# Move the sum and difference step on the normalised columns from GpSimd to the Vector engine, and simplify the GpSimd loop and the waits around it

A Trainium2 kernel in raw Bass, reviewed for correctness before it was run.

## The reference

~~~python
import numpy as np
import jax
import jax.numpy as jnp
def _softmax(x, axis=-1):
    return jax.nn.softmax(x, axis=axis)
def _gelu(x):
    return jax.nn.gelu(x, approximate=True)
def _silu(x):
    return jax.nn.silu(x)
def _sigmoid(x):
    return jax.nn.sigmoid(x)
def _layernorm(x, axis=-1, eps=1e-05):
    m = jnp.mean(x, axis=axis, keepdims=True)
    v = jnp.var(x, axis=axis, keepdims=True)
    return (x - m) / jnp.sqrt(v + eps)
def _scatter_add(tgt, idx, src, axis=0):
    return tgt.at[idx].add(src)
def _segment_sum(src, seg, n):
    return jax.ops.segment_sum(src, seg, n)
kernel_name = 'mk_prb_d1_jaxref_r4_402321'
def setup_inputs(seed: int=0):
    np.random.seed(seed)
    _w = jnp.asarray
    def _L0_attn_setup():
        import jax, jax.numpy as jnp
        import numpy as np
        _A = np.array([[1, 1, 1, 0, 1, 1, 1, 0, 0, 0, 1, 1], [1, 1, 0, 1, 1, 1, 0, 0, 0, 1, 1, 0], [1, 0, 1, 1, 1, 0, 0, 0, 1, 1, 0, 1], [0, 1, 1, 1, 0, 0, 0, 1, 1, 0, 1, 1], [0, 0, 0, 0, 1, 1, 1, 1, 1, 1, 1, 1], [1, 1, 1, 1, 0, 0, 0, 0, 0, 0, 0, 0], [0, 0, 0, 0, 1, 1, 1, 1, 0, 0, 0, 0], [1, 1, 0, 0, 1, 1, 0, 0, 1, 1, 0, 0], [1, 0, 1, 0, 1, 0, 1, 0, 1, 0, 1, 0], [0, 1, 0, 1, 0, 1, 0, 1, 0, 1, 0, 1], [1, 0, 0, 1, 1, 0, 0, 1, 1, 0, 0, 1], [0, 1, 1, 0, 0, 1, 1, 0, 0, 1, 1, 0]], dtype=np.float32)
        _H = jnp.asarray(np.concatenate([_A.T, np.eye(12, dtype=np.float32)], axis=1))
        def _fractal_dimension(x):
            s = x.reshape(-1)
            sn = (s - s.min()) / (s.max() - s.min() + 1e-10)
            counts = []
            for sc in (2, 4, 8, 16, 32):
                blk = sn[:sc * sc]
                counts.append(jnp.maximum(jnp.sum(blk > blk.mean()).astype(jnp.float32), 1.0))
            lx = jnp.log(jnp.array([2.0, 4.0, 8.0, 16.0, 32.0], dtype=jnp.float32))
            ly = jnp.log(jnp.stack(counts))
            n = jnp.float32(5.0)
            num = n * jnp.sum(lx * ly) - jnp.sum(lx) * jnp.sum(ly)
            den = n * jnp.sum(lx * lx) - jnp.sum(lx) ** 2
            return jnp.clip(-num / den, 1.0, 2.0)
        def _wave_filter(D, d):
            k = jnp.fft.fftfreq(d).astype(jnp.float32)
            ka = jnp.abs(k) + 1e-08
            omega = 1.0 + 0.2 * D
            a = 1.0 + 0.5 * D
            b = 0.1 * D
            real = jnp.sin(omega * D + a * ka)
            phase = omega * D - ka + b * ka ** 2
            return real * jnp.exp(1j * phase)
        def _golay_correct(bits):
            syn = (bits @ _H.T > 0.5).astype(jnp.float32)
            w = syn.sum(-1)
            _, idx = jax.lax.top_k(syn, 3)
            take = (jnp.arange(3)[None, :] < jnp.minimum(w, 3.0)[:, None]).astype(jnp.float32)
            pattern = (jax.nn.one_hot(idx, 24, dtype=jnp.float32) * take[..., None]).sum(axis=1)
            do_fix = ((w > 0) & (w <= 3))[:, None]
            return jnp.where(do_fix, jnp.mod(bits + pattern, 2.0), bits)
        key = jax.random.key(seed)
        k1, k2, k3 = jax.random.split(key, 3)
        B, S, E = (8, 512, 256)
        x = jax.random.normal(k1, (B, S, E), dtype=jnp.float32)
        W_el = jax.random.normal(k2, (E, 24), dtype=jnp.float32) * 0.02
        b_el = jnp.zeros((24,), dtype=jnp.float32)
        W_le = jax.random.normal(k3, (24, E), dtype=jnp.float32) * 0.02
        b_le = jnp.zeros((E,), dtype=jnp.float32)
        return {'x': x, 'W_el': W_el, 'b_el': b_el, 'W_le': W_le, 'b_le': b_le}
    _L0_attn_in = _L0_attn_setup()
    def _L0_ffn_setup():
        import jax, jax.numpy as jnp
        import numpy as np
        N_EMBD = 256
        N_STATE = 1024
        key = jax.random.key(seed)
        k_x, k_w1, k_b1, k_w2, k_b2 = jax.random.split(key, 5)
        x = jax.random.normal(k_x, (4, 512, N_EMBD), dtype=jnp.float32)
        w1 = jax.random.normal(k_w1, (N_EMBD, N_STATE), dtype=jnp.float32) * (1.0 / np.sqrt(N_EMBD))
        b1 = jax.random.normal(k_b1, (N_STATE,), dtype=jnp.float32) * 0.02
        w2 = jax.random.normal(k_w2, (N_STATE, N_EMBD), dtype=jnp.float32) * (1.0 / np.sqrt(N_STATE))
        b2 = jax.random.normal(k_b2, (N_EMBD,), dtype=jnp.float32) * 0.02
        return {'x': x, 'w1': w1, 'b1': b1, 'w2': w2, 'b2': b2}
    _L0_ffn_in = _L0_ffn_setup()
    _d = {'L0_attn_x': _L0_attn_in['x'], 'L0_attn_W_el': _L0_attn_in['W_el'], 'L0_attn_b_el': _L0_attn_in['b_el'], 'L0_attn_W_le': _L0_attn_in['W_le'], 'L0_attn_b_le': _L0_attn_in['b_le'], 'L0_ffn_w1': _L0_ffn_in['w1'], 'L0_ffn_b1': _L0_ffn_in['b1'], 'L0_ffn_w2': _L0_ffn_in['w2'], 'L0_ffn_b2': _L0_ffn_in['b2']}
    _x0 = _d['L0_attn_x']
    _d['L0_attn_x'] = jax.random.normal(jax.random.fold_in(jax.random.key(seed), 1), (2, 4096, 256), dtype=_x0.dtype)
    del _x0
    return _d
def reference(L0_attn_x, L0_attn_W_el, L0_attn_b_el, L0_attn_W_le, L0_attn_b_le, L0_ffn_w1, L0_ffn_b1, L0_ffn_w2, L0_ffn_b2):
    def _L0_attn_ref(x, W_el, b_el, W_le, b_le):
        import jax, jax.numpy as jnp
        import numpy as np
        _A = np.array([[1, 1, 1, 0, 1, 1, 1, 0, 0, 0, 1, 1], [1, 1, 0, 1, 1, 1, 0, 0, 0, 1, 1, 0], [1, 0, 1, 1, 1, 0, 0, 0, 1, 1, 0, 1], [0, 1, 1, 1, 0, 0, 0, 1, 1, 0, 1, 1], [0, 0, 0, 0, 1, 1, 1, 1, 1, 1, 1, 1], [1, 1, 1, 1, 0, 0, 0, 0, 0, 0, 0, 0], [0, 0, 0, 0, 1, 1, 1, 1, 0, 0, 0, 0], [1, 1, 0, 0, 1, 1, 0, 0, 1, 1, 0, 0], [1, 0, 1, 0, 1, 0, 1, 0, 1, 0, 1, 0], [0, 1, 0, 1, 0, 1, 0, 1, 0, 1, 0, 1], [1, 0, 0, 1, 1, 0, 0, 1, 1, 0, 0, 1], [0, 1, 1, 0, 0, 1, 1, 0, 0, 1, 1, 0]], dtype=np.float32)
        _H = jnp.asarray(np.concatenate([_A.T, np.eye(12, dtype=np.float32)], axis=1))
        def _fractal_dimension(x):
            s = x.reshape(-1)
            sn = (s - s.min()) / (s.max() - s.min() + 1e-10)
            counts = []
            for sc in (2, 4, 8, 16, 32):
                blk = sn[:sc * sc]
                counts.append(jnp.maximum(jnp.sum(blk > blk.mean()).astype(jnp.float32), 1.0))
            lx = jnp.log(jnp.array([2.0, 4.0, 8.0, 16.0, 32.0], dtype=jnp.float32))
            ly = jnp.log(jnp.stack(counts))
            n = jnp.float32(5.0)
            num = n * jnp.sum(lx * ly) - jnp.sum(lx) * jnp.sum(ly)
            den = n * jnp.sum(lx * lx) - jnp.sum(lx) ** 2
            return jnp.clip(-num / den, 1.0, 2.0)
        def _wave_filter(D, d):
            k = jnp.fft.fftfreq(d).astype(jnp.float32)
            ka = jnp.abs(k) + 1e-08
            omega = 1.0 + 0.2 * D
            a = 1.0 + 0.5 * D
            b = 0.1 * D
            real = jnp.sin(omega * D + a * ka)
            phase = omega * D - ka + b * ka ** 2
            return real * jnp.exp(1j * phase)
        def _golay_correct(bits):
            syn = (bits @ _H.T > 0.5).astype(jnp.float32)
            w = syn.sum(-1)
            _, idx = jax.lax.top_k(syn, 3)
            take = (jnp.arange(3)[None, :] < jnp.minimum(w, 3.0)[:, None]).astype(jnp.float32)
            pattern = (jax.nn.one_hot(idx, 24, dtype=jnp.float32) * take[..., None]).sum(axis=1)
            do_fix = ((w > 0) & (w <= 3))[:, None]
            return jnp.where(do_fix, jnp.mod(bits + pattern, 2.0), bits)
        B, S, E = x.shape
        D = _fractal_dimension(x)
        filt = _wave_filter(D, E)
        x1 = jnp.fft.ifft(jnp.fft.fft(x, axis=-1) * filt, axis=-1).real.astype(x.dtype)
        lat = x1 @ W_el + b_el
        bits = (jax.nn.sigmoid(lat) > 0.5).astype(jnp.float32).reshape(B * S, 24)
        corrected = _golay_correct(bits).reshape(B, S, 24)
        return x1 + corrected @ W_le + b_le
    def _L0_ffn_ref(x, w1, b1, w2, b2):
        import jax, jax.numpy as jnp
        import numpy as np
        N_EMBD = 256
        N_STATE = 1024
        h = jax.nn.gelu(jnp.einsum('bse,eh->bsh', x, w1) + b1, approximate=False)
        return jnp.einsum('bsh,he->bse', h, w2) + b2
    x = L0_attn_x
    xn = _layernorm(x, axis=-1)
    x = x + _L0_attn_ref(xn, L0_attn_W_el, L0_attn_b_el, L0_attn_W_le, L0_attn_b_le) + _L0_ffn_ref(xn, L0_ffn_w1, L0_ffn_b1, L0_ffn_w2, L0_ffn_b2)
    return x
_drawn_inputs = setup_inputs
def setup_inputs(seed=0):
    import zlib
    import numpy as np
    out = dict(_drawn_inputs(seed))
    spreads = {'L0_attn_b_el': (0.0, 0.371), 'L0_attn_b_le': (0.0, 0.1)}
    factors = {'L0_ffn_b1': 7.17, 'L0_ffn_b2': 4.921}
    for name, (base, spread) in spreads.items():
        noise = np.random.default_rng([zlib.crc32(name.encode()), seed]).standard_normal(out[name].shape)
        drawn = base * np.exp(spread * noise) if base else spread * noise
        out[name] = jnp.asarray(drawn.astype(out[name].dtype))
    for name, factor in factors.items():
        out[name] = (out[name] * factor).astype(out[name].dtype)
    return out
~~~

## The kernel before

This version passed the check below.

Parts that the change does not touch are left out, as marked.

~~~python
import math
import struct
from contextlib import ExitStack
import concourse.bass as bass
from concourse import mybir
F32, F32R, BF16, U32 = mybir.dt.float32, mybir.dt.float32r, mybir.dt.bfloat16, mybir.dt.uint32
ALU = mybir.AluOpType
ACT = mybir.ActivationFunctionType
AX = mybir.AxisListType
P = 128
TOKENS, E, HID, LAT, SYN = 2 * 4096, 256, 1024, 24, 12
TILES = TOKENS // P
CT = 4
CTOK = CT * P
CHUNKS = TILES // CT
KB = E // P
MB = HID // P
HF = E // 2
HR = 4
BANK = 512
W1_PARTS = ((0, 2), (2, 4), (4, 6), (6, MB))
W1_LOADS = ((0, 2), (2, 4), (4, MB))
W2_PARTS = ((0, 2), (2, 4), (4, MB))
W2_LOADS = ((0, 4), (4, MB))
SCALES = (2, 4, 8, 16, 32)
NS = len(SCALES)
PREFIX = [s * s for s in SCALES]
FR = max(PREFIX) // E
FRE = FR * E // P
LN_EPS = 1e-5
SEG = 32
IDLE = 12
HALF = CT // 2
GTOK = HALF * P
HEAD = 1
GROUPS = 3
ROWS = GROUPS * SEG
LOOK = 4
LAST_PIECES = ((0, slice(0, CTOK)), (1, slice(0, GTOK)), (1, slice(GTOK, CTOK)))
SINE = [(-1.0) ** n / math.factorial(2 * n + 1) for n in range(8)]
PAIRS = len(SINE) // 2
COLS = 2 * KB
TOP_WORD = float(struct.unpack("<I", struct.pack("<f", 25.0))[0])
K_MASK = 0
K_CLOG = K_MASK + NS * FRE
K_NUM = K_CLOG + NS * FRE
K_INVN = K_NUM + FRE
K_C1 = K_INVN + NS
K_C2 = K_C1 + COLS
K_ODD = K_C2 + COLS
K_EVEN = K_ODD + PAIRS * COLS
K_WK = K_EVEN + PAIRS * COLS
K_END = K_WK + COLS
S_B1 = 0
S_BLE = S_B1 + MB
S_B2 = S_BLE + KB
S_WEL = S_B2 + KB
S_END = S_WEL + KB * LAT
def build(nc, x, xt, small, latent, w1, w2, ident, consts, basis, codes, out):
    ctx = ExitStack()
    with ctx:
        def sb(name, shape, dt):
            return ctx.enter_context(nc.sbuf_tensor(name, shape, dt))
        def ps(name, shape, dt):
            return ctx.enter_context(nc.psum_tensor(name, shape, dt))
        def sem(name):
            return ctx.enter_context(nc.semaphore(name))
# ... lines 68 to 70 left out
        xn0 = rows_sb[1][:, :, :].rearrange("p a (j e) -> p (a j) e", e=E)
        xc0 = rows_sb[0]
        xn = sb("xn", [P, KB, CTOK], F32)
        uv = sb("uv", [P, KB, CTOK], F32)
        xT_hi = [sb(f"xT_hi{i}", [P, KB, CTOK], F32R) for i in range(2)]
        xT_lo = [sb(f"xT_lo{i}", [P, KB, CTOK], F32R) for i in range(2)]
# ... lines 77 to 159 left out
        xn0_done, t0_done, t0_hi, t0_lo = sem("xn0_done"), sem("t0_done"), sem("t0_hi"), sem("t0_lo")
        fr_taken, xc0_made = sem("fr_taken"), sem("xc0_made")
        centred, scaled = sem("centred"), sem("scaled")
        t_hi, t_lo = sem("t_hi"), sem("t_lo")
        turned, u_hi, u_lo = sem("turned"), sem("u_hi"), sem("u_lo")
        up_done = sem("up_done")
        gelu_done, h_hi_done, h_lo_done = sem("gelu_done"), sem("h_hi_done"), sem("h_lo_done")
# ... lines 167 to 174 left out
        rows_dram = nc.dram_tensor("rows_dram", (2, 2, P * CT), F32, kind="Internal").ap()
        CW = CT * E
# ... lines 177 to 184 left out
        def part_of(loads, m0):
            return [n for n, (a, b) in enumerate(loads) if a <= m0 < b][0]
        last_out = out[(CHUNKS - 1) * P:CHUNKS * P, :].rearrange("p (k t) -> p k t", k=KB)
        block = ctx.enter_context(nc.Block())
        @block.sync
        def _(sp):
# ... lines 191 to 216 left out
            def spread_rows(c):
                par = c % 2
                sp.wait_ge(rstd_done, c + HEAD + 1)
                sp.wait_ge(mean_done, c)
                if c > 2:
# ... lines 222 to 225 left out
                if c > 2:
                    sp.wait_ge(scaled, c - 2)
                elif c == 2:
                    sp.wait_ge(turned, KB)
                else:
                    sp.wait_ge(t0_done, 2)
                sp.dma_start(rows_sb[par][:, :, :].rearrange("p a t -> p (a t)"),
# ... lines 233 to 246 left out
            spread_rows(1)
            load_x(2)
            load_xt(0)
            load_xt(2)
            load_xt(3)
            for c in range(1, CHUNKS - 1):
                if c + 2 < CHUNKS:
                    load_x(c + 2)
                spread_rows(c + 1)
                if c + 3 < CHUNKS:
                    load_xt(c + 3)
                sp.wait_ge(summed, KB * c)
                sp.dma_start(out[(c - 1) * P:c * P, :],
                             xt_sb[:, c - 1, :, :].rearrange("p k t -> p (k t)")).then_inc(stored, 16)
            sp.wait_ge(summed, KB * (CHUNKS - 1))
            sp.dma_start(out[(CHUNKS - 2) * P:(CHUNKS - 1) * P, :],
                         xt_sb[:, CHUNKS - 2, :, :].rearrange("p k t -> p (k t)")).then_inc(stored, 16)
            for n in (0, 2):
                k, tok = LAST_PIECES[n]
                sp.wait_ge(tail_out, n + 1)
                sp.dma_start(last_out[:, k, tok], xt_sb[:, CHUNKS - 1, k, tok]).then_inc(stored, 16)
            sp.wait_ge(stored, 16 * (CHUNKS - 1 + len(LAST_PIECES)))
        @block.gpsimd
        def _(pool):
            nc.gpsimd.memset(eps[:], LN_EPS).then_inc(pool_set, 1)
            nc.gpsimd.memset(minus_half[:], -0.5).then_inc(pool_set, 1)
            nc.gpsimd.memset(ones[:], 1.0).then_inc(pool_set, 1)
            nc.gpsimd.memset(cw[:].bitcast(F32), 0.0).then_inc(cw_set, 1)
            nc.gpsimd.memset(le3[:], 0.0).then_inc(le_set, 1)
            pool.wait_ge(pool_set, 3)
            links = [0]
            def then(ins):
                links[0] += 1
                ins.then_inc(pool_link, 1)
                pool.wait_ge(pool_link, links[0])
            def inverse_root(step, par, tiles=slice(0, CT), mean=True):
                pool.wait_ge(stat_done, step + 1)
                nc.gpsimd.tensor_tensor(var_eps[:, tiles], mv[par][:, tiles, 1], eps[:, tiles],
                                        ALU.add).then_inc(veps_done, 1)
                if mean:
                    nc.gpsimd.tensor_copy(row_nums[par][:, 0, tiles], mv[par][:, tiles, 0]).then_inc(mean_done, 1)
                pool.wait_ge(veps_done, step + 1)
                nc.gpsimd.tensor_tensor(row_nums[par][:, 1, tiles], var_eps[:, tiles], minus_half[:, tiles],
                                        ALU.pow).then_inc(rstd_done, 1)
            def turn(c, first=False):
                if first:
                    pool.wait_ge(xc0_made, 1)
                else:
                    pool.wait_ge(scaled, c)
                    pool.wait_ge(u_lo, c)
                columns = xc0 if first else xn
                for k, op in enumerate((ALU.add, ALU.subtract)):
                    nc.gpsimd.tensor_tensor(uv[:, k, :], columns[:, 0, :], columns[:, 1, :], op).then_inc(turned, 1)
            for g in range(2):
                inverse_root(g, 0, slice(g * HALF, (g + 1) * HALF), mean=False)
            inverse_root(1 + HEAD, 1)
            pool.wait_ge(angle_made, 1)
            wide = [P, PAIRS, COLS]
            t, s, s2, s4 = angle[:, :], powers[:, 0, :], powers[:, 1, :], powers[:, 2, :]
            odd = con[:, K_ODD:K_ODD + PAIRS * COLS].rearrange("p (n c) -> p n c", c=COLS)
            even = con[:, K_EVEN:K_EVEN + PAIRS * COLS].rearrange("p (n c) -> p n c", c=COLS)
            then(nc.gpsimd.tensor_tensor(s, t, t, ALU.mult))
            nc.gpsimd.tensor_tensor(s2, s, s, ALU.mult)
            then(nc.gpsimd.tensor_tensor(quads[:], odd, s.unsqueeze(1).broadcast_to(wide), ALU.mult))
            nc.gpsimd.tensor_tensor(s4, s2, s2, ALU.mult)
            then(nc.gpsimd.tensor_tensor(quads[:], quads[:], even, ALU.add))
            by_two = quads[:].rearrange("p (n two) c -> p n two c", two=2)
            nc.gpsimd.tensor_tensor(weighted[:], t, con[:, K_WK:K_WK + COLS], ALU.mult)
            then(nc.gpsimd.tensor_tensor(halves2[:], by_two[:, :, 1, :], s2.unsqueeze(1).broadcast_to([P, 2, COLS]),
                                         ALU.mult))
            then(nc.gpsimd.tensor_tensor(halves2[:], halves2[:], by_two[:, :, 0, :], ALU.add))
            then(nc.gpsimd.tensor_tensor(series[:], halves2[:, 1, :], s4, ALU.mult))
            then(nc.gpsimd.tensor_tensor(series[:], series[:], halves2[:, 0, :], ALU.add))
            then(nc.gpsimd.tensor_tensor(series[:], series[:], weighted[:], ALU.mult))
            nc.gpsimd.tensor_tensor(filt_w[:], series[:, 0:KB], series[:, KB:2 * KB], ALU.mult).then_inc(filt_made, 1)
            turn(0, first=True)
            inverse_root(2 + HEAD, 0)
            turn(1)
            with pool.Fori(0, (CHUNKS - 4) // 2) as i:
                for u in range(2):
                    turn(2 * i + 2 + u)
                    inverse_root(2 * i + 3 + u + HEAD, 1 - u)
            turn(CHUNKS - 2)
            inverse_root(CHUNKS - 1 + HEAD, 1)
            turn(CHUNKS - 1)
        @block.scalar
        def _(act):
            act.wait_ge(pool_set, 2)
            nc.scalar.activation(early[:], eps[:], ACT.Gelu)
            def columns_hi(c, par):
                act.wait_ge(scaled, c)
                nc.scalar.copy(xT_hi[par][:, :, :], xn[:, :, :]).then_inc(t_hi, 1)
            def turned_hi(c, first=False):
                act.wait_ge(turned, KB * (c + 1))
                if not first:
                    act.wait_ge(wave_done, c)
                nc.scalar.copy(uv_hi[:, :, :], uv[:, :, :]).then_inc(u_hi, 1)
            def latents_rest(c, first=False):
                act.wait_ge(lat_done, c + 1)
                if not first:
                    act.wait_ge(bits_done, c)
                nc.scalar.mul(rest[:], p_l[SEG:SEG + LAT, :], -1.0).then_inc(rest_done, 1)
            def gelu(c, m, first=False):
                act.wait_ge(up_done, MB * c + m + 1)
                if not (first and m < 2):
                    act.wait_ge(h_lo_done, MB * c + m - 1)
                nc.scalar.activation(h[m % 2][:], p_h[:, m % 2, :], ACT.Gelu,
                                     bias=small_sb[:, S_B1 + m:S_B1 + m + 1]).then_inc(gelu_done, 1)
            def hidden_hi(c, m, first=False):
                act.wait_ge(gelu_done, MB * c + m + 1)
                if not (first and m < HR):
                    act.wait_ge(down_done, MB * c + m + 1 - HR)
                nc.scalar.copy(h_hi[m % HR][:], h[m % 2][:]).then_inc(h_hi_done, 1)
            def chunk(c, par):
                for m in range(MB):
                    gelu(c, m)
                    hidden_hi(c, m)
                    if m == 0:
                        latents_rest(c)
                    if m == 1:
                        turned_hi(c)
                    if m == 4:
                        columns_hi(c + 1, 1 - par)
            def first_branch_chunk(c, par):
                for m in range(MB):
                    gelu(c, m)
                    hidden_hi(c, m)
                    if m == 0:
                        latents_rest(c - 1, first=True)
# ... lines 376 to 419 left out
            for g in range(2):
                last = nc.scalar.copy(half_tokens(xc0, g), half_bank(g))
            last.then_inc(xc0_made, 1)
            gelu(0, 4, first=True)
            hidden_hi(0, 4, first=True)
# ... lines 425 to 443 left out
            act.wait_ge(cw_made, 1)
            act.wait_ge(cw_set, 1)
            latent_made = p_g[:, SEG:SEG + KB * LAT].rearrange("p (k l) -> p k l", k=KB)
            nc.scalar.copy(cw[:, :, 0:LAT], latent_made).then_inc(cw_hi_ready, 1)
            columns_hi(1, 1)
            turned_hi(0, first=True)
            act.wait_ge(le_rest, 1)
            nc.scalar.copy(le_mid[:], le_r1[:]).then_inc(le_second, 1)
            act.wait_ge(le_second, 1)
            nc.scalar.copy(le3[SEG:SEG + LAT, :, :], le_mid[:]).then_inc(le_ready, 1)
            first_branch_chunk(1, 1)
            with act.Fori(1, CHUNKS // 2 - 1) as i:
                for u in range(2):
                    chunk(2 * i + u, u)
            chunk(CHUNKS - 2, 0)
            last_chunk(CHUNKS - 1)
        @block.vector
        def _(dve):
            nc.vector.memset(idle[:], 0.0).then_inc(idle_set, 1)
            nc.vector.memset(word[3 * SEG:P, :], 0.0).then_inc(word_set, 1)
            nc.vector.memset(word[2 * SEG:3 * SEG, :], 1.0).then_inc(word_set, 1)
            nc.vector.memset(word[0:2 * SEG, :], 0.0).then_inc(word_set, 1)
            links = [0]
            def then(ins):
                links[0] += 1
                ins.then_inc(link, 1)
                dve.wait_ge(link, links[0])
            def statistics(c, par):
                dve.wait_ge(x_in[par], all_to(c, par))
                for j in range(CT):
                    last = nc.vector.bn_stats(stats[:, j, :], x_sb[par][:, j, :])
                last.then_inc(stats_made, 1)
            def aggregate(par, tiles=range(CT)):
                for j in tiles:
                    last = nc.vector.bn_aggr(mv[par][:, j, :], stats[:, j, :])
                last.then_inc(stat_done, 1)
            def columns(c):
                return xt_sb[:, bass.ds(c, 1), :, :].rearrange("p c k t -> p (c k) t")
            def to_halves(numbers):
                return numbers.unsqueeze(1).broadcast_to([P, KB, CTOK])
            def centre(c, par):
                dve.wait_ge(xt_in[par], all_to(c, par))
                dve.wait_ge(rows_in[par], nth(c, par))
                if not (isinstance(c, int) and c == 1):
                    dve.wait_ge(turned, KB * c)
                    dve.wait_ge(t_hi, c - 1)
                nc.vector.tensor_tensor(xn[:, :, :], columns(c), to_halves(rows_sb[par][:, 0, :]),
                                        ALU.subtract).then_inc(centred, 1)
            def scale(c, par):
                dve.wait_ge(centred, c)
                nc.vector.tensor_tensor(xn[:, :, :], xn[:, :, :], to_halves(rows_sb[par][:, 1, :]),
                                        ALU.mult).then_inc(scaled, 1)
            def columns_lo(c, par):
                dve.wait_ge(t_hi, c)
                nc.vector.tensor_tensor(xT_lo[par][:, :, :], xn[:, :, :], xT_hi[par][:, :, :].bitcast(F32),
                                        ALU.subtract).then_inc(t_lo, 1)
            def turned_lo(c):
                dve.wait_ge(u_hi, c + 1)
                nc.vector.tensor_tensor(uv_lo[:, :, :], uv[:, :, :], uv_hi[:, :, :].bitcast(F32),
                                        ALU.subtract).then_inc(u_lo, 1)
            def hidden_lo(c, m):
                dve.wait_ge(h_hi_done, MB * c + m + 1)
                nc.vector.tensor_tensor(h_lo[m % HR][:], h[m % 2][:], h_hi[m % HR][:].bitcast(F32),
                                        ALU.subtract).then_inc(h_lo_done, 1)
            def take_bits(c, par):
                dve.wait_ge(rest_done, c + 1)
                nc.vector.scalar_tensor_tensor(out=word[SEG * par:SEG * par + LAT, :], in0=p_l[0:LAT, :],
                                               scalar=latent_sb[:, 0:1], in1=rest[:],
                                               op0=ALU.add, op1=ALU.is_gt).then_inc(bits_done, 1)
            def correct(c, gone=1):
                dve.wait_ge(checked, c + 1 + gone)
                nc.vector.tensor_scalar(cor[:], p_g[0:ROWS, :].bitcast(U32), TOP_WORD, None,
                                        ALU.is_gt).then_inc(cor_done, 1)
            def take_checks(c):
                dve.wait_ge(checked, c + 1)
                nc.vector.tensor_scalar(word[3 * SEG:3 * SEG + SYN, :], p_g[3 * SEG:3 * SEG + SYN, :], 0.5, None,
                                        ALU.is_gt).then_inc(syn_done, 1)
            def add_ffn(c):
                dve.wait_ge(down_done, MB * (c + 1))
                for k in range(KB):
                    xc = columns(c)[:, k, :]
                    nc.vector.scalar_tensor_tensor(out=xc, in0=p_f[:, k, :], scalar=bias[:, k:k + 1], in1=xc,
                                                   op0=ALU.add, op1=ALU.add).then_inc(ffn_added, 1)
            def add_sums(c):
                dve.wait_ge(le_done, c + 1)
                if not (isinstance(c, int) and c == CHUNKS - 1):
                    dve.wait_ge(ffn_added, KB * (c + 1))
                for k in range(KB):
                    xc = columns(c)[:, k, :]
                    nc.vector.tensor_tensor(xc, p_s[:, 0, :], xc, ALU.add).then_inc(sums_added, 1)
            def add_differences(c):
                dve.wait_ge(sums_added, KB * (c + 1))
                for k, op in ((0, ALU.add), (1, ALU.subtract)):
                    xc = columns(c)[:, k, :]
                    nc.vector.tensor_tensor(xc, xc, p_s[:, 1, :], op).then_inc(summed, 1)
            def chunk(c, par):
                b = c - 1
                statistics(c + 1, 1 - par)
                add_ffn(b)
                dve.wait_ge(stats_made, c + HEAD + 2)
                hidden_lo(c, 0)
                aggregate(1 - par)
                take_bits(c, par)
                hidden_lo(c, 1)
                turned_lo(c)
                hidden_lo(c, 2)
                correct(b)
                take_checks(c)
                hidden_lo(c, 3)
                centre(c + 1, 1 - par)
                scale(c + 1, 1 - par)
                hidden_lo(c, 4)
                add_sums(b)
                columns_lo(c + 1, 1 - par)
                hidden_lo(c, 5)
                add_differences(b)
                hidden_lo(c, 6)
                hidden_lo(c, 7)
            def first_branch_chunk(c, par):
                b = c - 1
                statistics(c + 1, 1 - par)
                add_ffn(b)
                dve.wait_ge(stats_made, c + HEAD + 2)
                hidden_lo(c, 0)
                aggregate(1 - par)
                take_bits(b, 1 - par)
                hidden_lo(c, 1)
                hidden_lo(c, 2)
                turned_lo(c)
                take_checks(b)
                take_bits(c, par)
                hidden_lo(c, 3)
                centre(c + 1, 1 - par)
                scale(c + 1, 1 - par)
                hidden_lo(c, 4)
                correct(b)
                take_checks(c)
                columns_lo(c + 1, 1 - par)
                hidden_lo(c, 5)
                add_sums(b)
                hidden_lo(c, 6)
                add_differences(b)
                hidden_lo(c, 7)
            def last_chunk(c, par):
                b = c - 1
                add_ffn(b)
                hidden_lo(c, 0)
                take_bits(c, par)
                hidden_lo(c, 1)
                turned_lo(c)
                hidden_lo(c, 2)
                correct(b)
                take_checks(c)
                hidden_lo(c, 3)
                hidden_lo(c, 4)
                add_sums(b)
                add_differences(b)
                hidden_lo(c, 5)
                correct(c)
                hidden_lo(c, 6)
                hidden_lo(c, 7)
                add_sums(c)
                add_differences(c)
                dve.wait_ge(summed, KB * (c + 1))
                for k, tok in LAST_PIECES:
                    dve.wait_ge(tail_down, k + 1)
                    xc = xt_sb[:, c, k, tok]
                    nc.vector.scalar_tensor_tensor(out=xc, in0=p_f[:, k, tok], scalar=bias[:, k:k + 1], in1=xc,
                                                   op0=ALU.add, op1=ALU.add).then_inc(tail_out, 1)
            def w1_part_lo(n):
                cols = slice(W1_PARTS[n][0] * P, W1_PARTS[n][1] * P)
                dve.wait_ge(w1_hi_ready, n + 1)
                nc.vector.tensor_tensor(w1_lo[:, :, cols], w1_f[:, :, cols], w1_hi[:, :, cols].bitcast(F32),
                                        ALU.subtract).then_inc(w1_ready, 1)
            def w2_part_lo(n):
                m0, m1 = W2_PARTS[n]
                dve.wait_ge(w2_hi_ready, n + 1)
                nc.vector.tensor_tensor(w2_lo[:, m0:m1, :], w2_f[:, m0:m1, :], w2_hi[:, m0:m1, :].bitcast(F32),
                                        ALU.subtract).then_inc(w2_ready, 1)
            def normalise(g):
                dve.wait_ge(rstd_done, g + 1)
                for j in range(g * HALF, (g + 1) * HALF):
                    last = nc.vector.tensor_scalar(xn0[:, j, :], x_sb[0][:, j, :], mv[0][:, j, 0:1],
                                                   row_nums[0][:, 1, j:j + 1], ALU.subtract, ALU.mult)
                last.then_inc(xn0_done, 1)
            for j in range(HALF):
# ... lines 630 to 643 left out
            for g in range(2):
                dve.wait_ge(t0_hi, g + 1)
                nc.vector.tensor_tensor(half_tokens(xT_lo[0], g), half_bank(g), half_tokens(xT_hi[0], g).bitcast(F32),
                                        ALU.subtract).then_inc(t0_lo, 1)
            table = [P, NS, FRE]
            masks = con[:, K_MASK:K_MASK + NS * FRE].rearrange("p (s f) -> p s f", f=FRE)
# ... lines 650 to 657 left out
            then(nc.vector.tensor_tensor(fr_a[:], values, masks, ALU.mult))
            nc.vector.tensor_reduce(fr_s[:, 0, :], fr_a[:], AX.X, ALU.add).then_inc(part_sums, 1)
            hidden_lo(0, 0)
            w2_part_lo(0)
            dve.wait_ge(fr_summed, 1)
            then(nc.vector.tensor_tensor(fr_s[:, 1, :], p_g[:, 0:NS], con[:, K_INVN:K_INVN + NS], ALU.mult))
            then(nc.vector.tensor_tensor(fr_b[:], values, fr_s[:, 1, :].unsqueeze(2).broadcast_to(table), ALU.is_gt))
            then(nc.vector.tensor_tensor(fr_a[:], fr_b[:], masks, ALU.mult))
            nc.vector.tensor_reduce(fr_s[:, 2, :], fr_a[:], AX.X, ALU.add).then_inc(part_counts, 1)
            statistics(1, 1)
            hidden_lo(0, 1)
            w1_part_lo(2)
            dve.wait_ge(stats_made, 3)
            aggregate(1)
            hidden_lo(0, 2)
            dve.wait_ge(fr_counted, 1)
            then(nc.vector.tensor_scalar(fr_s[:, 3, :], p_g[:, 8:8 + NS], 1.0, None, ALU.max))
            then(nc.vector.tensor_tensor(fr_b[:], numbers, fr_s[:, 3, :].unsqueeze(2).broadcast_to(table), ALU.is_equal))
            then(nc.vector.tensor_tensor(fr_a[:], fr_b[:], logs, ALU.mult))
            nc.vector.tensor_reduce(fr_d[:, 0:1], fr_a[:].rearrange("p s f -> p (s f)"), AX.X,
                                    ALU.add).then_inc(logged, 1)
            w1_part_lo(3)
            w2_part_lo(1)
            hidden_lo(0, 3)
            dve.wait_ge(dim_made, 1)
            dim = fr_d[:, 1:2]
            then(nc.vector.tensor_scalar(dim, p_g[:, 16:17], 1.0, 2.0, ALU.max, ALU.min))
            then(nc.vector.scalar_tensor_tensor(out=scaled_d[:], in0=dim.broadcast_to([P, COLS]), scalar=0.2,
                                                in1=con[:, K_C2:K_C2 + COLS], op0=ALU.mult, op1=ALU.add))
            nc.vector.scalar_tensor_tensor(out=angle[:], in0=scaled_d[:], scalar=dim, in1=con[:, K_C1:K_C1 + COLS],
                                           op0=ALU.mult, op1=ALU.subtract).then_inc(angle_made, 1)
            w2_part_lo(2)
            hidden_lo(0, 4)
            dve.wait_ge(small_in, 16)
            wel = small_sb[:, S_WEL:S_END].rearrange("p (k l) -> p k l", k=KB)
            nc.vector.tensor_tensor(wel_t[:, 0, :], wel[:, 0, :], wel[:, 1, :], ALU.add)
            nc.vector.tensor_tensor(wel_t[:, 1, :], wel[:, 0, :], wel[:, 1, :], ALU.subtract)
            nc.vector.tensor_tensor(wel_t[:, 2, :], wel[:, 1, :], wel[:, 0, :], ALU.subtract).then_inc(wel_turned, 1)
            then(nc.vector.tensor_tensor(bias[:], small_sb[:, S_BLE:S_BLE + KB], small_sb[:, S_B2:S_B2 + KB], ALU.add))
            dve.wait_ge(latent_in, 16)
            nc.vector.tensor_tensor(le_t[:, 0, :], latent_sb[:, 1:1 + HF], latent_sb[:, 1 + HF:1 + E], ALU.add)
            nc.vector.tensor_tensor(le_t[:, 1, :], latent_sb[:, 1:1 + HF], latent_sb[:, 1 + HF:1 + E],
                                    ALU.subtract).then_inc(le_turned, 1)
            hidden_lo(0, 5)
            hidden_lo(0, 6)
            dve.wait_ge(le_first, 1)
            nc.vector.scalar_tensor_tensor(out=le_r1[:], in0=le_t[:], scalar=0.5, in1=le3[0:LAT, :, :],
                                           op0=ALU.mult, op1=ALU.subtract).then_inc(le_rest, 1)
            centre(1, 1)
            scale(1, 1)
            hidden_lo(0, 7)
            dve.wait_ge(c_hi_ready, 1)
            nc.vector.tensor_tensor(c_lo[:, :, :], c_f[:, :, :], c_hi[:, :, :].bitcast(F32), ALU.subtract)
            dve.wait_ge(cw_hi_ready, 1)
            latent_made = p_g[:, SEG:SEG + KB * LAT].rearrange("p (k l) -> p k l", k=KB)
            nc.vector.tensor_tensor(cw[:, :, SEG:SEG + LAT], latent_made, cw[:, :, 0:LAT].bitcast(F32),
                                    ALU.subtract).then_inc(c_ready, 1)
            columns_lo(1, 1)
            turned_lo(0)
            dve.wait_ge(le_second, 1)
            nc.vector.tensor_tensor(le3[2 * SEG:2 * SEG + LAT, :, :], le_r1[:], le_mid[:],
                                    ALU.subtract).then_inc(le_ready, 1)
            dve.wait_ge(xt_in[0], 16)
            first_branch_chunk(1, 1)
            with dve.Fori(1, CHUNKS // 2 - 1) as i:
                for u in range(2):
                    chunk(2 * i + u, u)
            chunk(CHUNKS - 2, 0)
            last_chunk(CHUNKS - 1, 1)
        @block.tensor
        def _(pe):
            mm = nc.tensor.matmul
            def up(c, par, m, first=False):
                if m == 0 and not first:
                    pe.wait_ge(t_lo, c)
                for n, (m0, _) in enumerate(W1_PARTS):
                    if first and m == m0:
                        pe.wait_ge(*((w1_hi_ready, 1) if n == 0 else (w1_ready, n + 1)))
                if not (first and m < 2):
                    pe.wait_ge(gelu_done, MB * c + m - 1)
                groups = 2 if first and m == 0 else 1
                for g in range(groups):
                    tok = slice(g * CTOK // groups, (g + 1) * CTOK // groups)
                    n = 0
                    for w, xp in ((w1_hi, xT_hi), (w1_lo, xT_hi), (w1_hi, xT_lo)):
                        if groups == 2:
                            if w is w1_lo and g == 0:
                                pe.wait_ge(w1_ready, 1)
                            elif w is w1_hi:
                                pe.wait_ge(t0_hi if xp is xT_hi else t0_lo, g + 1)
                        for k in range(KB):
                            last = mm(p_h[:, m % 2, tok], w[:, k, m * P:(m + 1) * P], xp[par][:, k, tok],
                                      start=(n == 0), stop=(n == 3 * KB - 1))
                            n += 1
                last.then_inc(up_done, 1)
            def down(c, m, first=False):
                pe.wait_ge(h_hi_done, MB * c + m + 1)
                if m == 0 and not first:
                    pe.wait_ge(ffn_added, KB * c)
                for n, (m0, _) in enumerate(W2_PARTS):
                    if first and m == m0:
                        pe.wait_ge(w2_ready, n + 1)
                r = m % HR
                for a in range(2):
                    for w in (w2_hi, w2_lo):
                        mm(p_f[:, a, :], w[:, m, a * HF:(a + 1) * HF], h_hi[r][:], start=(m == 0 and w is w2_hi), stop=False,
                           skip_group_check=True)
                pe.wait_ge(h_lo_done, MB * c + m + 1)
                for a in range(2):
                    last = mm(p_f[:, a, :], w2_hi[:, m, a * HF:(a + 1) * HF], h_lo[r][:], start=False, stop=(m == MB - 1),
                              skip_group_check=True)
                last.then_inc(down_done, 1)
            def last_down(c, m):
                pe.wait_ge(h_lo_done, MB * c + m + 1)
                r = m % HR
                for a in range(2):
                    for n, (w, hp) in enumerate(((w2_hi, h_hi), (w2_lo, h_hi), (w2_hi, h_lo))):
                        last = mm(p_f[:, a, :], w[:, m, a * HF:(a + 1) * HF], hp[r][:], start=False, stop=(n == 2),
                                  skip_group_check=True)
                    last.then_inc(tail_down, 1)
            def latents(c, par, first=False):
                if not first:
                    pe.wait_ge(bits_done, c)
# ... lines 781 to 785 left out
                last.then_inc(lat_done, 1)
            def filtered(c, first=False):
                pe.wait_ge(u_lo, c + 1)
                if not first:
                    pe.wait_ge(summed, KB * c)
                for k in range(2):
                    for n, (w, xp) in enumerate(((c_hi, uv_hi), (c_lo, uv_hi), (c_hi, uv_lo))):
                        last = mm(p_s[:, k, :], w[:, k, :], xp[:, k, :], start=(n == 0), stop=False,
                                  skip_group_check=True)
                last.then_inc(wave_done, 1)
            def checks(c, par):
                if isinstance(c, int) and c == 0:
                    pe.wait_ge(bits_done, 1)
                elif isinstance(c, int) and c == CHUNKS:
                    pe.wait_ge(syn_done, c)
                else:
                    pe.wait_ge(bits_done, c + 1)
                    pe.wait_ge(syn_done, c)
                mm(p_g[:, :], code[:, par, :], word[:], start=True, stop=True).then_inc(checked, 1)
            def le_products(c):
                pe.wait_ge(cor_done, c + 1)
                for a in range(2):
                    last = mm(p_s[:, a, :], le3[:, a, :], cor[:], start=False, stop=True, skip_group_check=True)
                last.then_inc(le_done, 1)
            def chunk(c, par):
# ... lines 811 to 873 left out
            def latent_weights():
                pe.wait_ge(c_copied, 1)
                pe.wait_ge(wel_turned, 1)
                for k in range(KB):
                    at = SEG + k * LAT
                    mm(p_g[:, at:at + LAT], c_f[:, 0, :], wel_t[:, 0, :], start=True, stop=False, skip_group_check=True)
                    last = mm(p_g[:, at:at + LAT], c_f[:, 1, :], wel_t[:, 1 + k, :], start=False, stop=True,
                              skip_group_check=True)
                last.then_inc(cw_made, 1)
# ... lines 883 to 913 left out
            first_branch_chunk(1, 1)
            with pe.Fori(1, CHUNKS // 2 - 1) as i:
                for u in range(2):
                    chunk(2 * i + u, u)
            chunk(CHUNKS - 2, 0)
            last_chunk(CHUNKS - 1, 1)
def constants():
    import numpy as np
    f4 = np.float32
    con = np.zeros((P, K_END), f4)
# ... lines 924 to 939 left out
    weight = np.where((r == 0) | (r == E // 2), 1.0, 2.0) / E / 2
    turned = np.concatenate([basis[:, :HF], basis[:, :HF] + basis[:, HF:], basis[:, :HF] - basis[:, HF:]], axis=1)
    by_block = lambda v: v.reshape(KB, P).T
    ka = ka.astype(np.float64)
# ... lines 944 to 960 left out
    for par in range(2):
# ... lines 962 to 967 left out
        codes[:, par, 0:ROWS] = fixed.reshape(P, ROWS)
    return np.eye(P, dtype=f4), con, turned.astype(f4), codes.reshape(P, 2 * P)
def layouts(inputs):
    import numpy as np
    x = np.asarray(inputs["L0_attn_x"])
    rows = x.reshape(P, CHUNKS, CT, KB, P).transpose(1, 4, 3, 0, 2)
# ... lines 974 to 981 left out
def kernel(**inputs):
    import numpy as np
    import concourse.bacc as bacc
    from concourse.bass_utils import run_bass_kernel_spmd as run
    nc = bacc.Bacc("TRN2", target_bir_lowering=False, num_devices=1)
    args = []
    arrays = {name: np.ascontiguousarray(a) for name, a in layouts(inputs).items()}
    for name, a in zip(("ident", "consts", "basis", "codes"), constants()):
        arrays[name] = a
    for name, a in arrays.items():
        args.append(nc.dram_tensor(name, a.shape, mybir.dt.from_np(a.dtype), kind="ExternalInput").ap())
    out = nc.dram_tensor("out", (CHUNKS * P, KB * CTOK), F32, kind="ExternalOutput").ap()
# ... lines 994 to 1000 left out
~~~

## The change

The sums and differences of the two column halves, which feed the filter matmuls, are now computed on the Vector engine instead of GpSimd. The Vector engine already produces `xn` and already forms `uv_lo`, so several cross-engine waits become its own program order. GpSimd keeps only the inverse standard deviations in steady state, in one uniform loop. Each `turn` is placed after the `scale` that feeds it and after the `turned_lo` that last read `uv`.

~~~diff
--- before.py
+++ after.py
@@ -287,17 +287,8 @@
                     nc.gpsimd.tensor_copy(row_nums[par][:, 0, tiles], mv[par][:, tiles, 0]).then_inc(mean_done, 1)
                 pool.wait_ge(veps_done, step + 1)
                 nc.gpsimd.tensor_tensor(row_nums[par][:, 1, tiles], var_eps[:, tiles], minus_half[:, tiles],
                                         ALU.pow).then_inc(rstd_done, 1)
-            def turn(c, first=False):
-                if first:
-                    pool.wait_ge(xc0_made, 1)
-                else:
-                    pool.wait_ge(scaled, c)
-                    pool.wait_ge(u_lo, c)
-                columns = xc0 if first else xn
-                for k, op in enumerate((ALU.add, ALU.subtract)):
-                    nc.gpsimd.tensor_tensor(uv[:, k, :], columns[:, 0, :], columns[:, 1, :], op).then_inc(turned, 1)
             for g in range(2):
                 inverse_root(g, 0, slice(g * HALF, (g + 1) * HALF), mean=False)
             inverse_root(1 + HEAD, 1)
             pool.wait_ge(angle_made, 1)
@@ -318,18 +309,11 @@
             then(nc.gpsimd.tensor_tensor(series[:], halves2[:, 1, :], s4, ALU.mult))
             then(nc.gpsimd.tensor_tensor(series[:], series[:], halves2[:, 0, :], ALU.add))
             then(nc.gpsimd.tensor_tensor(series[:], series[:], weighted[:], ALU.mult))
             nc.gpsimd.tensor_tensor(filt_w[:], series[:, 0:KB], series[:, KB:2 * KB], ALU.mult).then_inc(filt_made, 1)
-            turn(0, first=True)
-            inverse_root(2 + HEAD, 0)
-            turn(1)
-            with pool.Fori(0, (CHUNKS - 4) // 2) as i:
+            with pool.Fori(0, (CHUNKS - 2) // 2) as i:
                 for u in range(2):
-                    turn(2 * i + 2 + u)
-                    inverse_root(2 * i + 3 + u + HEAD, 1 - u)
-            turn(CHUNKS - 2)
-            inverse_root(CHUNKS - 1 + HEAD, 1)
-            turn(CHUNKS - 1)
+                    inverse_root(2 * i + 2 + u + HEAD, u)
         @block.scalar
         def _(act):
             act.wait_ge(pool_set, 2)
             nc.scalar.activation(early[:], eps[:], ACT.Gelu)
@@ -484,16 +468,23 @@
             def centre(c, par):
                 dve.wait_ge(xt_in[par], all_to(c, par))
                 dve.wait_ge(rows_in[par], nth(c, par))
                 if not (isinstance(c, int) and c == 1):
-                    dve.wait_ge(turned, KB * c)
                     dve.wait_ge(t_hi, c - 1)
                 nc.vector.tensor_tensor(xn[:, :, :], columns(c), to_halves(rows_sb[par][:, 0, :]),
                                         ALU.subtract).then_inc(centred, 1)
             def scale(c, par):
                 dve.wait_ge(centred, c)
                 nc.vector.tensor_tensor(xn[:, :, :], xn[:, :, :], to_halves(rows_sb[par][:, 1, :]),
                                         ALU.mult).then_inc(scaled, 1)
+            def turn(c, first=False):
+                if first:
+                    dve.wait_ge(xc0_made, 1)
+                else:
+                    dve.wait_ge(scaled, c)
+                columns = xc0 if first else xn
+                for k, op in enumerate((ALU.add, ALU.subtract)):
+                    nc.vector.tensor_tensor(uv[:, k, :], columns[:, 0, :], columns[:, 1, :], op).then_inc(turned, 1)
             def columns_lo(c, par):
                 dve.wait_ge(t_hi, c)
                 nc.vector.tensor_tensor(xT_lo[par][:, :, :], xn[:, :, :], xT_hi[par][:, :, :].bitcast(F32),
                                         ALU.subtract).then_inc(t_lo, 1)
@@ -552,8 +543,9 @@
                 hidden_lo(c, 3)
                 centre(c + 1, 1 - par)
                 scale(c + 1, 1 - par)
                 hidden_lo(c, 4)
+                turn(c + 1)
                 add_sums(b)
                 columns_lo(c + 1, 1 - par)
                 hidden_lo(c, 5)
                 add_differences(b)
@@ -575,8 +567,9 @@
                 hidden_lo(c, 3)
                 centre(c + 1, 1 - par)
                 scale(c + 1, 1 - par)
                 hidden_lo(c, 4)
+                turn(c + 1)
                 correct(b)
                 take_checks(c)
                 columns_lo(c + 1, 1 - par)
                 hidden_lo(c, 5)
@@ -702,8 +695,9 @@
             hidden_lo(0, 6)
             dve.wait_ge(le_first, 1)
             nc.vector.scalar_tensor_tensor(out=le_r1[:], in0=le_t[:], scalar=0.5, in1=le3[0:LAT, :, :],
                                            op0=ALU.mult, op1=ALU.subtract).then_inc(le_rest, 1)
+            turn(0, first=True)
             centre(1, 1)
             scale(1, 1)
             hidden_lo(0, 7)
             dve.wait_ge(c_hi_ready, 1)
@@ -713,8 +707,9 @@
             nc.vector.tensor_tensor(cw[:, :, SEG:SEG + LAT], latent_made, cw[:, :, 0:LAT].bitcast(F32),
                                     ALU.subtract).then_inc(c_ready, 1)
             columns_lo(1, 1)
             turned_lo(0)
+            turn(1)
             dve.wait_ge(le_second, 1)
             nc.vector.tensor_tensor(le3[2 * SEG:2 * SEG + LAT, :, :], le_r1[:], le_mid[:],
                                     ALU.subtract).then_inc(le_ready, 1)
             dve.wait_ge(xt_in[0], 16)
~~~

## The check

The check is the build for the chip, then a run in the instruction-level simulator with its race detector on. The run must end, and the outputs must be finite and agree with the reference within bounds. The ways it can end:

A. it passes
B. a data race: two accesses to the same memory (SBUF, PSUM or DRAM) that nothing orders, a PSUM bank conflict among them
C. a semaphore race: a wait that different increments can meet, or an increment or clear that is not ordered with a wait and can change what the wait sees
D. deadlock or hang: instructions wait on each other for ever, whether the build finds the cycle, the simulator stops, or the run times out
E. NaN or inf turns up in an output or on the way
F. wrong values: finite, but they differ from the reference by more than the check allows
G. a read of memory that was never written or still holds another tile's data, or an access out of bounds
H. the build refuses the kernel: no space, an operand or instruction that the hardware rules do not allow, or a check of the builder such as low-precision accumulation
I. the chip stops the program with an error

## The review, before the run

`CHUNKS` is 16, `KB` is 2, `HEAD` is 1.

**Counts on `turned`.** The prologue issues `turn(0)` and `turn(1)`, and `first_branch_chunk(1)` issues `turn(2)`. The loop covers c = 2..13 and issues 3..14, and `chunk(14)` issues 15. That is 16 turns and 32 increments. The last ACT wait, `turned_hi(15)`, needs `KB * 16` = 32. SP's `sp.wait_ge(turned, KB)` for `spread_rows(2)` needs both halves of `turn(0)`, the only reader of `xc0` in `rows_sb[0]`.

**GpSimd loop.** Before, the steps were 3 (par 0), 4..15, then 16 (par 1). Now `2 * i + 2 + u + HEAD` for i = 0..6 gives 3..16 with parity `u`: step 3 has par 0, step 4 par 1, step 16 par 1. They are the same steps and buffers.

**`row_nums`, `mv`, `var_eps` without the old throttle.** GpSimd no longer waits on `scaled`. The root for chunk c+1 waits for the aggregate inside DVE `chunk(c)`. That aggregate follows `centre(c)` and `centre(c-1)`, which waited on `rows_in`. So the DMA that read `row_nums` of the same parity has finished. So has the `pow` of chunk c that read `var_eps`, through `rstd_done`, SP and `rows_in`. For step 3, `stat_done` 4 comes after `centre(1)`, which needs `rstd_done` 3.

**`xn`.** `turn(c)` waits `scaled` c, so the same-engine read after write has its semaphore. `centre(c+1)` no longer waits on `turned`. However, `turned_lo(c)` comes before it on DVE and waits `u_hi` c+1, which ACT raises only after `turned` reaches `KB * (c + 1)`. The ACT read of `xn` is still covered by `t_hi`.

**`uv`, write to read.** ACT waits `turned`. The DVE read in `turned_lo` is ordered through `u_hi`, so the write has completed.

**`uv`, read to the next write.** ACT's read in `turned_hi(c)` ends before `u_hi` c+1, which `turned_lo(c)` waits for ahead of `turn(c+1)`. For DVE's own read in `turned_lo(c)`, inside the chunks, `turn(c+1)` waits `scaled` c+1. That count comes from a later DVE instruction than `turned_lo(c)`, so it covers that read.

**Least trusted place.** In the prologue `turned_lo(0)` is followed directly by `turn(1)`. There `scaled` 1 was raised before `turned_lo(0)`, and the old `u_lo` wait is gone. This write after read rests only on Vector program order. The Trainium skill's Vector engine page says the next op does not start until the pipe empties, absent special early-start cases, and its measured stale cases are reads after writes. The engine is a strict FIFO, so a later write should not overtake an earlier read. A detector that demands a semaphore even here would object at this point.

**Deadlock.**
- `turn(0)` waits `xc0_made`. ACT raises it before `gelu(0, 4)`, and DVE has already passed `hidden_lo(0, 6)`.
- `turn(1)` waits only on DVE's own earlier `scale(1, 1)`.
- In the chunks `turn` waits only on `scaled`, also DVE's own.
- From c = 2 on, ACT reaches `turned_hi(c)` at m = 1, by which time `gelu(c, 1)` has needed `h_lo_done` of 8c, which is later on DVE than `turn(c)`.
- SP's `spread_rows(2)` needs `turned` 2 and `rstd_done` 4; neither needs `rows_in` for chunk 2.

**Operands and numerics.** Both inputs are fp32 SBUF at partition 0, shape [128, 512], with the same add and subtract. There is no PSUM and no GpSimd PSUM access. The local `columns` shadows the helper only inside `turn`. Nothing new is read uninitialised, since `xc0_made` covers both token halves and `scaled` covers all of `xn`.

**Semaphores.** `turned` still has one incrementing engine and monotone thresholds. `scaled` only gains a waiter on Vector in place of the one on GpSimd.

Chances: A 80%, B 11%, C 2%, D 3%, E 0.5%, F 1.5%, G 0.5%, H 1%, I 0.5%.

Forecast: A

## The result

The version failed with a data race.

~~~text
RaceCondition: Single-core race (core 0)
WRITE(uv) without proper synchronization with prior op READ(uv) which is DVE instruction #70, but this WRITE is only synchronized with DVE instructions through #65.
Prior Instruction I-891 : DVE TensorTensor wait:S[u_hi]>=1 out=[dt.float32r@uv_lo_set:[[1024, 128], [1, 1024]]] in=[dt.float32@uv_set:[[1024, 128], [1, 1024]], dt.float32@uv_hi_set:[[1024, 128], [1, 1024]]] op=AluOpType.subtract  update:S[u_lo]++1
Current Instruction I-893 : DVE TensorTensor wait:S[scaled]>=1 out=[dt.float32@uv_set:[[1024, 128], [1, 512]]] in=[dt.float32@xn_set:[[1024, 128], [1, 512]], dt.float32@xn_set+512:[[1024, 128], [1, 512]]] op=AluOpType.add  update:S[turned]++1
~~~

## The repair

A later version passed the same check. Against the failing version:

~~~diff
--- before.py
+++ after.py
@@ -463,30 +463,32 @@
                 last.then_inc(stat_done, 1)
             def columns(c):
                 return xt_sb[:, bass.ds(c, 1), :, :].rearrange("p c k t -> p (c k) t")
             def to_halves(numbers):
                 return numbers.unsqueeze(1).broadcast_to([P, KB, CTOK])
             def centre(c, par):
                 dve.wait_ge(xt_in[par], all_to(c, par))
                 dve.wait_ge(rows_in[par], nth(c, par))
                 if not (isinstance(c, int) and c == 1):
-                    dve.wait_ge(t_hi, c - 1)
+                    dve.wait_ge(turned, KB * c)
+                    dve.wait_ge(t_lo, c - 1)
                 nc.vector.tensor_tensor(xn[:, :, :], columns(c), to_halves(rows_sb[par][:, 0, :]),
                                         ALU.subtract).then_inc(centred, 1)
             def scale(c, par):
                 dve.wait_ge(centred, c)
                 nc.vector.tensor_tensor(xn[:, :, :], xn[:, :, :], to_halves(rows_sb[par][:, 1, :]),
                                         ALU.mult).then_inc(scaled, 1)
             def turn(c, first=False):
                 if first:
                     dve.wait_ge(xc0_made, 1)
                 else:
                     dve.wait_ge(scaled, c)
+                    dve.wait_ge(u_lo, c)
                 columns = xc0 if first else xn
                 for k, op in enumerate((ALU.add, ALU.subtract)):
                     nc.vector.tensor_tensor(uv[:, k, :], columns[:, 0, :], columns[:, 1, :], op).then_inc(turned, 1)
             def columns_lo(c, par):
                 dve.wait_ge(t_hi, c)
                 nc.vector.tensor_tensor(xT_lo[par][:, :, :], xn[:, :, :], xT_hi[par][:, :, :].bitcast(F32),
                                         ALU.subtract).then_inc(t_lo, 1)
             def turned_lo(c):
                 dve.wait_ge(u_hi, c + 1)
~~~

## Which parts matter

Each of these was run through the same check:

- only the part of the repair at lines 472 to 472 (from `dve.wait_ge(t_hi, c - 1)`) of the failing version: failed with a data race, as before
- only the part of the repair at lines 484 to 484 (from `columns = xc0 if first else xn`) of the failing version: passed the check

## Why

The fault is in the Vector prologue, where `turned_lo(0)` is followed directly by `turn(1)`. `turned_lo(0)` reads `uv` whole and raises `u_lo`. `turn(1)` then overwrites `uv`, but its only wait is `dve.wait_ge(scaled, c)`, with c = 1.

The count `scaled` 1 comes from `scale(1, 1)`, which lies before the read. Counting Vector instructions from `scale(1, 1)` gives:

- `scale(1, 1)`
- `hidden_lo(0, 7)`, one later
- the subtraction into `c_lo`, two later
- the subtraction into `cw`, three later
- `columns_lo(1, 1)`, four later
- `turned_lo(0)`, five later

The tool names the read as "DVE instruction #70" and says the write is "only synchronized with DVE instructions through #65". The gap of five matches this list, so #65 is `scale(1, 1)` and #70 is `turned_lo(0)`. The waits agree: the prior instruction carries `S[u_hi]>=1`, which is `turned_lo(0)`, and the current one carries `S[scaled]>=1` with op add, which is the first half of `turn(1)`.

Before the change, `turn` ran on GpSimd and held `pool.wait_ge(u_lo, c)`. Since `turned_lo(c - 1)` brings `u_lo` to c, that wait ordered the overwrite after the read. The move to Vector dropped it and, for this pair, left program order alone between read and write. The detector does not count program order between these two Vector instructions as synchronisation.

The other turns do not have this gap. In `first_branch_chunk` and `chunk`, `turned_lo(c)` comes before `scale(c + 1)` on Vector, and `turn(c + 1)` waits `scaled` c + 1. That count comes from an instruction after the read. The wording "through #65" fits a rule by which a wait on one Vector instruction covers all earlier ones. Only in the prologue does a `turned_lo` stand between a `scale` and the `turn` that waits on its count.

The line that removes the fault is `dve.wait_ge(u_lo, c)` in `turn`. For `turn(1)` it waits for `u_lo` 1, which `turned_lo(0)` raises on completion. This is a real ordering of the write after the read, not a way of hiding it from the checker. It cannot deadlock, because the increment belongs to an earlier instruction of the same engine. The partial run with this line alone passed.

The two lines in `centre`, `dve.wait_ge(turned, KB * c)` and `dve.wait_ge(t_lo, c - 1)`, have nothing to do with this failure. They are skipped for `centre(1)`, so they change nothing before `turn(1)`, and the run with only them failed with a data race. The check does not need them:

- The read of `xn` in `turn(c - 1)` is covered by the `u_hi` wait in `turned_lo(c - 1)`, since ACT raises `u_hi` only after waiting on `turned`.
- The read in `columns_lo(c - 1)` is covered by the later wait on `stats_made`, whose increment comes after it on Vector.

The message of the partial run is not printed. That it stopped at the same pair is to be expected from the code but is not shown. Moving `turn(1)` elsewhere in the prologue was not run.

## On a chip

Harm on a chip is not shown. The Trainium skill's "VectorE: DVE Perf Modes" page says that a next instruction which is not held starts before the pipe has emptied, and that program order does not make a read after write safe, but it measures no write after read on one engine. By the code, `turn(1)` first writes `uv[:, 0, :]`, the half that `turned_lo(0)` streams first, so damage looks unlikely, yet nothing shown settles it.

## The review in hindsight

The review found the exact pair and the exact missing wait, and named it the least trusted place: "This write after read rests only on Vector program order." It then chose A and gave B 11%. The step that went wrong is "The engine is a strict FIFO, so a later write should not overtake an earlier read." That answers a question about the hardware, while the check was the race detector, and the forecast leaned without support on the detector accepting queue order, though the review did note that a detector which demands a semaphore would object here.

The review had already used the right test one paragraph earlier. For the chunks it said that the `scaled` count "comes from a later DVE instruction than `turned_lo(c)`, so it covers that read". The same test on the prologue gives a count from an earlier instruction, as the review itself noted, so no wait covers the read.

The code pointed the same way. The Vector stream waits on its own increments through `then`, `stats_made`, `centred` and `sums_added`. In the lines shown, its reuse of `fr_a` and `fr_b` lies behind such a wait. The removed `u_lo` wait was the one for this very pair.

The appeal to the pipe emptying was also weak. The operands of `turned_lo(0)` and `turn(1)` start at partition 0 and there is no pointer scalar, so by the page's model `turn(1)` is not held, and the early start is the case that applies.

## What to carry to other kernels

When work moves onto the Vector engine and that engine already reads or writes its buffers, keep each removed wait on the list until some other wait or an explicit drain is found that orders the same pair of accesses, because this race detector does not accept program order on that engine, not even for a write after a read. For each overwrite that rests on a wait, find the last read on the same compute engine and check that the awaited count is raised by that reader, by a compute instruction after it, or by another engine after waiting for one of them. Readers on other engines need their own check, and the count of a later DMA need not cover an earlier DMA. Do this separately for prologues: their order of calls can differ from the loop body's, as it did here.
